# A change to a kernel

A Trainium2 kernel in raw Bass. Each change is traced through the code before it is run; then its result is given, and at the end why.

## The inputs

From the reference program:

~~~python
kernel_name = 'mk_flamingo_gated_d2_seqx_r4_423b48'
~~~

The reference program's inputs, by name, type and shape:

~~~text
x: float32 [8, 256, 512]
ctx_2048: float32 [8, 256, 512]
mask_BxS2_bk0: bool [8, 256]
g_xattn: float32 [2]
g_ffn: float32 [2]
L0_xattn_ssm_kernel: float32 [32, 512]
L0_xattn_D: float32 [32]
L0_ffn_w1: float32 [1408, 512]
L0_ffn_w2: float32 [1408, 512]
L0_ffn_w3: float32 [512, 1408]
L1_ffn_w1: float32 [2048, 512]
L1_ffn_w2: float32 [2048, 512]
L1_ffn_w3: float32 [512, 2048]
~~~

## The kernel

This version passes the check below. Parts that the changes do not touch are left out, as marked.

~~~python
from contextlib import ExitStack
import concourse.bass as bass
from concourse import mybir
ALU = mybir.AluOpType
ACT = mybir.ActivationFunctionType
F32 = mybir.dt.float32
BF16 = mybir.dt.bfloat16
FP16 = mybir.dt.float16
U8 = mybir.dt.uint8
AX = mybir.AxisListType
P = 128
MAGIC = 1.5 * 2.0 ** 23
QMAX = 127.0
# ... lines 14 to 16 left out
USCALE = 256.0
GSIZE = 64
def at(v, off, dims):
    return bass.AP(v.tensor, v.offset + off, [v.ap[0]] + dims)
def flamingo_two_layers(nc, xc, cx, ctxt_in, ctx_in, mask, g_xattn, g_ffn, taps_in, dskip, a_w, b_w, out):
    NT = xc.shape[0]
    L = xc.shape[2]
    B, C = ctx_in.shape[0], ctx_in.shape[1]
    H = taps_in.shape[0]
    E = C // H
    LB = L // P
    HALVES = C // P
    FA = a_w.shape[2] // LB
    FB = b_w.shape[2] // LB
    JA, JB = FA // P, FB // P
    G = 2
    NP = 36
# ... lines 34 to 37 left out
    TAP = taps_in.shape[1]
    AW = LB * FA
    AC = AW // 4
    BCH = 1024
    NBC = 3 * LB * FB // BCH
    PERW = NBC // 3
    NCB = FB // 512
    NGX, NGH = L // GSIZE, FB // GSIZE
    SC = 1.0 / float(L) ** 0.5
    CA = [(0, 512), (512, 512), (1024, 384)]
    UPA = [(2, 3), (0, 1), (4, 5)]
    CONV_ORDER = (2, 3, 0, 1)
    assert L == 512 and C == 256 and E == 8 and B == 8 and NT == H // G == B * HALVES and FA == 1408 and FB == 2048
    with ExitStack() as ctx:
        def sb(name, shape, dt=F32):
            return ctx.enter_context(nc.sbuf_tensor(name, shape, dt))
        def sem(name):
            return ctx.enter_context(nc.semaphore(name))
        x_sb = sb("x_sb", [P, NT, L])
        ident = sb("ident", [P, P])
        ones = sb("ones", [P, P])
        magic = sb("magic", [P, 2])
        gates = sb("gates", [P, 4])
# ... lines 61 to 66 left out
        neg_half = sb("neg_half", [P, 1])
        a_abs = sb("a_abs", [P, 3, 4])
        b_abs = sb("b_abs", [P, 3, PERW])
        tot = sb("tot", [P, 8])
        a_mean = sb("a_mean", [P, 4])
        a_inv = sb("a_inv", [P, 4])
# ... lines 73 to 82 stand in the diff
        R_B = R_F + 10240
        R_M = R_B + 12288
        SPACE = R_M + 4608
        arena = sb("phase_space", [P, SPACE])
        def view(off, shape, dt=F32):
            n = 1
            for s in shape:
                n *= s
            words = n if dt == F32 else n // 2
            v = arena[:, off:off + words]
            if dt != F32:
                v = v.bitcast(dt)
            if len(shape) == 1:
                return v
            names = "abcd"[:len(shape)]
            return v.rearrange(f"p ({' '.join(names)}) -> p {' '.join(names)}", **dict(zip(names, shape)))
# ... lines 99 to 104 left out
        prod = [[view(R_F + (2 * k + hh) * 32 * SLOTS, [32 * SLOTS]) for hh in range(G)] for k in range(2)]
# ... lines 106 to 112 stand in the diff
        fa_ti = [view(R_F + 2816 + k * FA // 2, [FA], BF16) for k in range(2)]
        fa_hT = [view(R_F + 4224 + k * FA // 2, [JA, P], BF16) for k in range(2)]
        fa_s = [view(R_F + 5632 + k * 512, [512]) for k in range(2)]
# ... lines 116 to 132 left out
        fb_h = [view(R_F + k * FB, [FB]) for k in range(2)]
        fb_s = [view(R_F + 4096 + k * 512, [512]) for k in range(2)]
        fb_xh = [view(R_F + 5120 + k * L, [L]) for k in range(2)]
        fb_gx = [view(R_F + 6144 + k * 4 * NGX, [4, NGX]) for k in range(2)]
        fb_gh = [view(R_F + 6208 + k * 4 * NGH, [4, NGH]) for k in range(2)]
# ... lines 138 to 144 left out
        def bank(i):
            return psum[:, i, :]
        def bank4(i):
            return psum[:, i, :].rearrange("p (k c) -> p k c", k=4)
        kpad = nc.dram_tensor("kpad", [H, TAP], F32, kind="Internal").ap()
        x2d = nc.dram_tensor("x_between", [HALVES, B, P, L], F32, kind="Internal").ap()
        out_t = out.rearrange("b (u p) l -> (b u) p l", p=P)
        s_gate = sem("gates_loaded")
# ... lines 153 to 158 stand in the diff
        s_tanh = sem("gates_done")
        s_xl = [sem(f"x_loaded{i}") for i in range(NT)]
        s_cx = [sem(f"context_loaded{i}") for i in range(2)]
        s_tp = [sem(f"toeplitz_loaded{i}") for i in range(2)]
# ... lines 163 to 166 left out
        s_qc = sem("conv_x_copied")
        s_kv = sem("pairs_ready")
        s_y = sem("conv_summed")
        s_prod = sem("products_ready")
        s_fold = sem("products_folded")
# ... lines 172 to 174 left out
        s_sq = sem("squares_ready")
        s_res = sem("heads_reduced")
# ... lines 177 to 199 left out
        f_r = sem("a_residual_done")
        f_st = [sem(f"x_stored{i}") for i in range(2)]
        s_b = [sem(f"b_weight_loaded{i}") for i in range(2)]
        s_bs = sem("b_weight_signed")
        s_ba = sem("b_weight_summed")
# ... lines 205 to 220 left out
        t_red = sem("b_sums_reduced")
        t_tot = sem("b_totals")
        t_fac = sem("b_factors")
        g_xn = sem("g_x_normed")
        g_x = sem("g_x_scale_steps")
# ... lines 226 to 233 left out
        g_h = sem("g_h_done")
        h_x = sem("g_h_steps")
        h_q = sem("h_rounded")
        h_u = sem("h_dequantised")
# ... lines 238 to 243 stand in the diff
        def ln_sums(dve, stage, n):
            nc.vector.bn_stats(ln_bn[:, stage, n % 2, :], x_sb[:, n, :]).then_inc(s_ln[stage], 1)
# ... lines 246 to 252 left out
        def ln_root(pool, stage, n):
            pool.wait_ge(s_ln[stage], 4 * n + 4)
            nc.gpsimd.tensor_tensor(ln_rs[:, stage, n:n + 1], ln_ve[:, stage, n:n + 1], neg_half[:, :], ALU.pow
                                    ).then_inc(s_rs[stage], 1)
# ... lines 257 to 269 left out
        with nc.Block() as block:
            @block.sync
            def _(sp):
                def load_context(n):
                    if n >= 2:
                        sp.wait_ge(s_kv, n - 1)
                        sp.wait_ge(s_sq, n - 1)
                    sp.dma_start(cx_sb[n % 2], cx[n]).then_inc(s_cx[n % 2], 16)
                def load_x(n):
                    sp.dma_start(x_sb[:, n, :], xc[n]).then_inc(s_xl[n], 16)
# ... lines 280 to 286 stand in the diff
                    if w == 2:
# ... lines 288 to 309 left out
                def load_b(j):
                    if j < 2:
                        sp.wait_ge(s_rt, NT)
                        sp.wait_ge(s_prod, 2 * NT)
                    else:
                        sp.wait_ge(s_ba, j - 1)
                    sp.dma_start(b_in[j % 2], b_w[j // PERW][:, (j % PERW) * BCH:(j % PERW + 1) * BCH]
                                 ).then_inc(s_b[j % 2], 16)
                def load_rows(b):
                    if b == 0:
                        sp.wait_ge(s_y, 2 * NT)
                    sp.dma_start(ctxT[:, b, :, :].rearrange("p l c -> p (l c)"), ctxt_in[b]).then_inc(c_ctx[b], 16)
                def load_memory(b):
                    if b == 0:
                        sp.wait_ge(f_up, 3 * NT)
                    if b == 2:
# ... lines 326 to 339 stand in the diff
                    if n + 2 < NT:
# ... lines 341 to 345 left out
                    if n + 2 < NT:
                        load_toeplitz(n + 2)
                    if n >= NT - 2:
                        turn_x(n + 2 - NT)
# ... lines 350 to 357 stand in the diff
                        sp.wait_ge(s_r0, NT)
                        sp.dma_start(mask_u8, mask.rearrange("b c -> (b c)").rearrange("(a n) -> a n", a=1)
# ... lines 360 to 383 stand in the diff
                    sp.wait_ge(g_hi, n + 1)
                    sp.wait_ge(g_lo, n + 1)
                    if n >= 2:
                        sp.wait_ge(g_up, n * NCB - NCB)
                    sp.dma_start_transpose(fb_qT[k].rearrange("p a k c -> p (a k) c"),
                                           fb_qp[k].rearrange("p a l -> p (a l)")).then_inc(g_xT[k], 16)
                def fb_turn_hidden(n, half):
                    k = n % 2
                    sp.wait_ge(h_hi, n * 4 + 2 * half + 2)
                    sp.wait_ge(h_lo, n * 4 + 2 * half + 2)
# ... lines 394 to 398 left out
                    for part in range(2):
                        sp.dma_start_transpose(fb_hT[k][:, part, half * JB // 2:(half + 1) * JB // 2, :],
# ... lines 401 to 407 stand in the diff
                    for half in range(2):
                        fb_turn_hidden(n, half)
            @block.gpsimd
            def _(pool):
                def pairs(n):
                    k = n % 2
                    pool.wait_ge(s_cx[k], 16 * (n // 2 + 1))
                    if n >= 2:
                        pool.wait_ge(s_y, 2 * n - 2)
                    rows = LB * G * B
# ... lines 418 to 423 left out
                def conv_offset(n):
                    pool.wait_ge(s_rs[0], n + 1)
                    nc.gpsimd.tensor_tensor(ln_off[:, n:n + 1], ln_nm[:, 0, n:n + 1], ln_rs[:, 0, n:n + 1], ALU.mult
                                            ).then_inc(s_off, 1)
# ... lines 428 to 462 left out
                def b_norm(n):
                    ln_root(pool, 3, n)
# ... lines 465 to 471 stand in the diff
                nc.gpsimd.memset(magic[:, 1:2], -MAGIC).then_inc(s_const, 1)
# ... lines 473 to 483 stand in the diff
                    if n + 1 < NT:
# ... lines 485 to 498 left out
                for t in range(NT + 1):
# ... lines 500 to 509 left out
                    if t == 4:
                        pool.wait_ge(c_mk, 16)
                        nc.gpsimd.tensor_scalar(at_neg, mask_u8.rearrange("p (b c) -> p b c", b=B), -1.0, -NEG,
                                                ALU.add, ALU.mult).then_inc(c_neg, 1)
                    if t >= NT - 2 and t < NT:
                        c_norm(t - (NT - 2))
                for i in range(NT):
                    if i + 2 < NT:
                        c_norm(i + 2)
                    if i == 6:
                        b_norm(0)
                    if i == 8:
                        b_norm(1)
                for n in range(NT):
                    if n + 2 < NT:
                        b_norm(n + 2)
                    pool.wait_ge(g_r, n + 1)
                    pool.dma_start(out_t[(n % B) * HALVES + n // B], x_sb[:, n, :]).then_inc(g_st[n % 2], 16)
                for k in range(2):
                    pool.wait_ge(g_st[k], 16 * (NT // 2))
            @block.tensor
# ... lines 531 to 542 stand in the diff
                    pe.wait_ge(s_prod, freed)
                    for lb in range(LB):
                        last = nc.tensor.transpose(bank4(to)[:, lb, :], res[n % 3][:, lb, :], ident[:, :])
                    last.then_inc(s_rt, 1)
                def conv_block(n, hh, lo):
                    for li in range(lo + 1):
                        last = nc.tensor.matmul(at(bank(4 * hh + lo), 0, [[64, B], [1, NP]]),
# ... lines 550 to 570 stand in the diff
                        w = TOT_STEP[n]
                        pe.wait_ge(s_red, w + 1)
                        nc.tensor.matmul(bank(4)[:, w:w + 1], ones[:, :], tot[:, w:w + 1], start=True, stop=True
                                         ).then_inc(s_tot, 1)
                    for lo in CONV_ORDER:
# ... lines 576 to 579 left out
                        last = conv_block(n, 1, lo)
# ... lines 581 to 595 left out
                def a_down_product(t):
                    pe.wait_ge(f_hT[t % 2], 16 * (t // 2 + 1))
                    if t >= 2:
                        pe.wait_ge(f_r, t - 1)
                    else:
                        pe.wait_ge(s_re, NT - 1 + t)
                    for c in range(JA):
                        last = nc.tensor.matmul(bank(6 + t % 2), fa_hT[t % 2][:, c, :], a_wT[2][:, c, :],
                                                start=(c == 0), stop=(c == JA - 1))
                    last.then_inc(f_dn, 1)
# ... lines 606 to 645 left out
                def b_chunk(n, c):
# ... lines 647 to 656 left out
                    for w in range(2):
                        for kk in range(2 * LB):
                            last = nc.tensor.matmul(bank(2 * (m % 3) + w), fb_qT[n % 2][:, kk % 2, kk // 2, :],
                                                    b_wT[w][:, kk // 2, c * 512:(c + 1) * 512],
                                                    start=(kk == 0), stop=(kk == 2 * LB - 1))
                    last.then_inc(g_up, 1)
                def b_down(n):
                    k = n % 2
                    if n >= 2:
                        pe.wait_ge(g_r, n - 1)
# ... lines 667 to 673 stand in the diff
                            for part in range(2):
                                last = nc.tensor.matmul(bank(6 + k), fb_hT[k][:, part, c, :], b_wT[2][:, c, :],
# ... lines 676 to 683 stand in the diff
                    if t == 0:
# ... lines 685 to 688 left out
                    if t >= 2:
                        a_down_product(t - 2)
# ... lines 691 to 700 stand in the diff
                        c_turn_x(i + 1)
                    if i == 1:
# ... lines 703 to 711 stand in the diff
                turn_p(NT - 1)
                readout(NT - 2)
                b_chunk(0, 1)
                readout(NT - 1)
                for n in range(NT):
                    if n >= 1:
# ... lines 718 to 734 stand in the diff
                                         at(src, 0, [[E, G], [2 * E, LB * B], [1, 4]]), ACT.Copy).then_inc(s_qc, 1)
                def square(n):
                    act.wait_ge(s_cx[n % 2], 16 * (n // 2 + 1))
                    if n >= 2:
                        act.wait_ge(s_y, 2 * n - 2)
                    kv_k = kv[n % 2].rearrange("p l g c -> p (l g c)")
                    nc.scalar.activation(at(kv_k, 0, [[NP, LB * G * B], [1, E]]),
                                         at(cx_sb[n % 2], 0, [[EX, LB * G * B], [1, E]]), ACT.Square).then_inc(s_sq, 1)
                def norm_q(n):
                    act.wait_ge(s_off, n + 1)
                    if n >= 2:
                        act.wait_ge(s_xt, n - 1)
                    nc.scalar.activation(xh_c[n % 2], x_sb[:, n, :], ACT.Identity, bias=ln_off[:, n:n + 1],
                                         scale=ln_rs[:, 0, n:n + 1]).then_inc(s_xh, 1)
# ... lines 749 to 785 left out
                def sign_b(j):
                    act.wait_ge(s_b[j % 2], 16 * (j // 2 + 1))
                    nc.scalar.activation(chunk_of(b_flat, j, BCH), b_in[j % 2], ACT.Sign).then_inc(s_bs, 1)
                    act.wait_ge(s_bs, j + 1)
                    nc.scalar.activation(b_in[j % 2], b_in[j % 2], ACT.Abs,
                                         accum_out=b_abs[:, j // PERW, j % PERW:j % PERW + 1]).then_inc(s_ba, 1)
# ... lines 792 to 805 left out
                def copy_p(i):
# ... lines 807 to 809 left out
                    nc.scalar.activation(at_pT[i % 2], bank4(4)[:, 0:HALVES, :], ACT.Copy).then_inc(c_pe, 1)
                def fb_round_x(n):
                    act.wait_ge(g_x, 8 * n + 8)
                    nc.scalar.activation(fb_q[n % 2], fb_q[n % 2], ACT.Identity, bias=magic[:, 0:1]).then_inc(g_q, 1)
                def fb_high_x(n):
                    act.wait_ge(g_u, n + 1)
                    if n >= 2:
# ... lines 817 to 822 stand in the diff
                act.dma_start(gates[:, 2:4], g_ffn.rearrange("(a n) -> a n", a=1).to_broadcast([P, 2])
# ... lines 824 to 835 stand in the diff
                for n in range(NT):
                    if n + 1 < NT:
                        copy_q(n + 1)
# ... lines 839 to 851 left out
                for t in range(NT):
# ... lines 853 to 857 left out
                        a_round_x(t + 3)
# ... lines 859 to 866 stand in the diff
                for i in range(NT):
                    softmax(i)
                    if i >= 1:
                        copy_p(i - 1)
# ... lines 871 to 882 stand in the diff
                    if c == 0:
# ... lines 884 to 893 stand in the diff
# ... lines 894 to 899 left out
# ... lines 900 to 905 stand in the diff
                    for half in range(2):
                        round_h(n, half)
# ... lines 908 to 910 left out
            def _(dve):
                def products(n, hh):
                    dve.wait_ge(s_y, 2 * n + hh + 1)
                    dve.wait_ge(s_qc, n + 1)
# ... lines 915 to 921 stand in the diff
                                            at(q, 0, [[EX, rows], [1, 4], [1, E]]), ALU.mult)
                    nc.vector.tensor_tensor(at(y, NP, [[64, rows], [E, 3], [1, E]]), at(y, E, [[64, rows], [E, 3], [1, E]]),
                                            at(q, 0, [[EX, rows], [0, 3], [1, E]]), ALU.mult)
                    nc.vector.tensor_tensor(at(pr, 32, [[SLOTS, rows], [4, 2], [1, 4]]),
                                            at(y, 32, [[64, rows], [0, 2], [1, 4]]),
                                            at(q, 4, [[EX, rows], [4, 2], [1, 4]]), ALU.mult).then_inc(s_fold, 1)
                    dve.wait_ge(s_fold, 2 * n + hh + 1)
                    side = at(pr, 1, [[SLOTS, rows], [9, 3], [1, E]])
                    nc.vector.tensor_tensor(side, side, at(y, NP, [[64, rows], [E, 3], [1, E]]), ALU.add).then_inc(s_prod, 1)
                def fold_heads(n, hh):
                    dve.wait_ge(s_prod, 2 * n + hh + 1)
                    pr = prod[n % 2][hh]
                    rows = LB * B
                    nc.vector.tensor_tensor(at(pr, 0, [[SLOTS, rows], [1, 16]]), at(pr, 0, [[SLOTS, rows], [1, 16]]),
                                            at(pr, 16, [[SLOTS, rows], [1, 16]]), ALU.add).then_inc(s_fold2, 1)
# ... lines 937 to 943 left out
                def a_scale_x(t):
                    k = t % 4
                    dve.wait_ge(f_xn, t + 1)
                    nc.vector.tensor_reduce(sm[:, k, 0:1], fa_xh[t % 2], AX.X, ALU.max, apply_absolute_value=True
                                            ).then_inc(f_xs, 1)
                    dve.wait_ge(f_xs, 4 * t + 1)
                    nc.vector.tensor_scalar(sm[:, k, 1:2], sm[:, k, 0:1], TINY, 1.0 / QMAX, ALU.max, ALU.mult
                                            ).then_inc(f_xs, 1)
                    dve.wait_ge(f_xs, 4 * t + 2)
                    nc.vector.reciprocal(sm[:, k, 2:3], sm[:, k, 1:2]).then_inc(f_xs, 1)
                    nc.vector.tensor_scalar(sm[:, k, 3:5], a_mean[:, 0:2], sm[:, k, 1:2], None, ALU.mult
                                            ).then_inc(f_xs, 1)
                def a_product(t, c):
# ... lines 957 to 964 stand in the diff
                                                   fa_s[m % 2][:, 0:w], ALU.mult, ALU.mult).then_inc(f_h, 1)
# ... lines 966 to 976 left out
                def a_residual(t):
                    dve.wait_ge(f_dn, t + 1)
                    dve.wait_ge(f_hs, 4 * t + 4)
                    nc.vector.scalar_tensor_tensor(x_sb[:, t, :], bank(6 + t % 2), sm[:, t % 4, 8:9], x_sb[:, t, :],
                                                   ALU.mult, ALU.add).then_inc(f_r, 1)
# ... lines 982 to 1008 left out
                def group_scales(src, gx, sm_k, s_steps, base):
# ... lines 1010 to 1015 left out
                    nc.vector.tensor_reduce(sm_k[0], gx[:, 1, :], AX.X, ALU.max).then_inc(s_steps, 1)
                    dve.wait_ge(s_steps, base + 3)
                    nc.vector.tensor_scalar(gx[:, 2, :], gx[:, 2, :], QMAX, None, ALU.mult).then_inc(s_steps, 1)
# ... lines 1019 to 1021 left out
                    nc.vector.tensor_scalar(gx[:, 3, :], gx[:, 1, :], sm_k[1], USCALE, ALU.mult, ALU.mult
                                            ).then_inc(s_steps, 1)
# ... lines 1024 to 1036 stand in the diff
                    k = n % 2
                    dve.wait_ge(g_q, n + 1)
                    dve.wait_ge(g_x, 8 * n + 7)
                    nc.vector.scalar_tensor_tensor(grouped(fb_q[k]), grouped(fb_q[k]), MAGIC,
                                                   spread(fb_gx[k][:, 3, :], NGX), ALU.subtract, ALU.mult
                                                   ).then_inc(g_u, 1)
                def fb_low_x(n):
                    dve.wait_ge(g_hi, n + 1)
                    nc.vector.tensor_tensor(fb_qp[n % 2][:, 1, :], fb_q[n % 2], fb_qp[n % 2][:, 0, :], ALU.subtract
                                            ).then_inc(g_lo, 1)
                def fb_product(n, c):
# ... lines 1048 to 1060 stand in the diff
                    for half in range(2):
                        cols, gr = slice(half * FB // 2, (half + 1) * FB // 2), slice(half * NGH // 2, (half + 1) * NGH // 2)
                        nc.vector.tensor_tensor(grouped(fb_t[k][:, cols]), grouped(fb_h[k][:, cols]),
                                                spread(fb_gh[k][:, 2, gr], NGH // 2), ALU.mult).then_inc(h_x, 1)
                def deq_h(n, half):
                    k = n % 2
                    dve.wait_ge(h_q, n * 2 + half + 1)
# ... lines 1068 to 1071 left out
                def low_h(n, g):
                    dve.wait_ge(h_hi, n * 4 + g + 1)
# ... lines 1074 to 1089 stand in the diff
                        a_weight_mean(TOT_STEP[n])
                    fold_heads(n, 0)
# ... lines 1092 to 1094 left out
                        nc.vector.reciprocal(a_inv[:, w:w + 1], a_mean[:, w:w + 1]).then_inc(s_mean, 1)
# ... lines 1096 to 1101 stand in the diff
                    if n + 1 in TOT_STEP:
# ... lines 1103 to 1119 stand in the diff
                    if t >= NT - 3:
# ... lines 1121 to 1124 left out
                    if t == 8:
                        dve.wait_ge(c_mk, 16)
                        nc.vector.tensor_reduce(valid[:, :], mask_u8.rearrange("p (b c) -> p b c", b=B), AX.X, ALU.max
# ... lines 1128 to 1137 stand in the diff
                        weight(i - 1)
                    if i == 1:
                        a_residual(NT - 1)
                    if i + 3 < NT:
# ... lines 1142 to 1163 stand in the diff
                c_residual(NT - 2)
                b_stats(NT - 3)
                c_residual(NT - 1)
                b_stats(NT - 2)
# ... lines 1168 to 1176 stand in the diff
                    fb_product(n, 2)
                    if 1 <= n < NT - 1:
# ... lines 1179 to 1191 stand in the diff
    import concourse.bacc as bacc
    from concourse.bass_utils import run_bass_kernel_spmd
    x, c = np.asarray(inputs["x"]), np.asarray(inputs["ctx_2048"])
    B, C, L = x.shape
# ... lines 1196 to 1207 left out
        rows = [w.reshape(-1, L // P, P).transpose(2, 1, 0).reshape(P, -1) for w in (w1, w2)]
# ... lines 1209 to 1220 left out
~~~

## The check

Each version is built for the chip and then run in the instruction-level simulator with its race detector on. The run must end, and the outputs must be finite and agree with the reference within bounds. A version can fail by a data race, a semaphore race, a deadlock, NaN or inf, wrong values, a read of memory that it has not written, or a refusal by the build. The simulator fills memory that was never written with NaN and refuses most reads of bytes that still belong to an earlier tile.

## Change 1, to the kernel above

~~~diff
--- before.py
+++ after.py
@@ -73,10 +73,11 @@
         a_down = sb("a_down", [P, 1])
         b_fac = sb("b_fac", [P, 4])
         d_sb = sb("d_sb", [H, 1])
+        d_first = sb("d_first", [P, 2 * G])
         valid = sb("valid", [P, B])
         sm = sb("a_scalars", [P, 4, 12])
         asm = sb("attention_scalars", [P, 4, 4])
-        fb_sm = sb("b_scalars", [P, 2, 8])
+        fb_sm = sb("b_scalars", [P, 4, 8])
         R_A = 0
         R_C = 8448
         R_F = R_C + 8192
@@ -106,7 +107,7 @@
         toep = [view(R_C + 2 * NKV + 2 * NCX + k * G * L, [G, L]) for k in range(2)]
         w_in = [view(R_B + k * AW, [AW]) for k in range(2)]
         xh_c = [view(R_B + 2 * AW + k * L, [L]) for k in range(2)]
-        q_ext = [view(R_M + k * 768, [G, 384]) for k in range(2)]
+        q_ext = [view(off, [G, 384]) for off in (R_M, R_M + 768, R_F + 5120)]
         res = [view(R_M + 1536 + k * L, [LB, P]) for k in range(3)]
         rt = [view(R_M + 3072 + k * L, [L]) for k in range(2)]
         fa_h = [view(R_F + k * FA, [FA]) for k in range(2)]
@@ -153,6 +154,8 @@
         s_dk = sem("d_loaded")
         s_kin = sem("taps_loaded")
         s_dadd = sem("d_folded")
+        s_dfirst = sem("d_first_loaded")
+        s_tfix = sem("toeplitz_d_added")
         s_kpad = sem("taps_stored")
         s_id = sem("identity_zeroed")
         s_const = sem("constants_set")
@@ -238,6 +241,7 @@
         h_hi = sem("h_high")
         h_lo = sem("h_low")
         h_T = [[sem(f"h_transposed{i}_{half}") for half in range(2)] for i in range(2)]
+        g_ds = sem("g_down_scaled")
         g_dn = sem("g_down_done")
         g_r = sem("g_residual_done")
         g_st = [sem(f"stored{i}") for i in range(2)]
@@ -280,7 +284,9 @@
                 def load_toeplitz(n):
                     if n >= 2:
                         sp.wait_ge(s_y, 2 * n - 2)
-                    rows = kpad[n * G:n * G + G, :]
+                    if n == 2:
+                        sp.wait_ge(s_kpad, 16)
+                    rows = (kpad if n >= 2 else taps_in)[n * G:n * G + G, :]
                     sp.dma_start(toep[n % 2], bass.AP(rows.tensor, rows.offset, [[1, P], [TAP, G], [1, L]])
                                  ).then_inc(s_tp[n % 2], 16)
                 def load_weight(w, j):
@@ -326,14 +332,13 @@
                         sp.wait_ge(f_r, NT)
                     sp.dma_start(at_mem[b], ctx_in[b].rearrange("(u p) l -> p u l", p=P)).then_inc(c_mem[b], 16)
                 load_context(0)
+                load_toeplitz(0)
                 load_x(0)
                 load_x(1)
                 load_context(1)
+                load_toeplitz(1)
                 load_x(2)
-                sp.wait_ge(s_kpad, 16)
-                load_toeplitz(0)
                 load_x(3)
-                load_toeplitz(1)
                 for n in range(NT):
                     if n + 4 < NT:
                         load_x(n + 4)
@@ -350,8 +355,6 @@
                 for t in range(NT + 1):
                     if t < NT - 2:
                         turn_x(t + 2)
-                    if t < B:
-                        load_rows(t)
                     if t >= 1:
                         turn_hidden(t - 1)
                     if t == 2:
@@ -360,24 +363,28 @@
                                      .to_broadcast([P, B * C])).then_inc(c_mk, 16)
                     if t >= 3:
                         store_between(t - 3)
-                    if 2 <= t < NT - 1:
-                        load_b(t - 2)
+                    if t % 2 == 0 and t < NT:
+                        load_rows(t // 2)
+                    if t % 2 == 1 and 3 <= t < NT - 1:
+                        load_b((t - 3) // 2)
                     if 12 <= t < NT:
                         reload(2 * t - 24)
                         reload(2 * t - 23)
                 load_memory(0)
                 load_memory(1)
+                load_b(6)
+                load_b(7)
                 store_between(NT - 2)
                 store_between(NT - 1)
                 for b in range(2, B):
                     load_memory(b)
                     reload(B + b - 2)
-                    if b >= 3:
-                        load_b(NT - 6 + b)
+                    if b >= 4:
+                        load_b(b + 4)
                 reload(NT - 2)
-                load_b(NT + 2)
+                load_b(12)
                 reload(NT - 1)
-                for j in range(NT + 3, NBC):
+                for j in range(13, 2 * PERW):
                     load_b(j)
                 def fb_turn_x(n):
                     k = n % 2
@@ -401,7 +408,10 @@
                                                fb_tp[k][:, part, half * FB // 2:(half + 1) * FB // 2]
                                                ).then_inc(h_T[k][half], 16)
                 fb_turn_x(0)
+                load_b(2 * PERW)
                 fb_turn_x(1)
+                for j in range(2 * PERW + 1, NBC):
+                    load_b(j)
                 for n in range(NT):
                     if 1 <= n < NT - 1:
                         fb_turn_x(n + 1)
@@ -465,7 +475,6 @@
                     if n >= 2:
                         pool.wait_ge(g_x, 8 * (n - 2) + 8)
                     ln_norm(pool, 3, n, fb_xh[n % 2], g_xn)
-                nc.gpsimd.memset(neg_half[:, :], -0.5).then_inc(s_const, 1)
                 nc.gpsimd.memset(ident[:, :], 0.0).then_inc(s_id, 1)
                 nc.gpsimd.memset(ones[:, :], 1.0).then_inc(s_const, 1)
                 nc.gpsimd.memset(magic[:, 0:1], MAGIC).then_inc(s_const, 1)
@@ -473,11 +482,10 @@
                 pool.wait_ge(s_id, 1)
                 nc.gpsimd.affine_select(out=ident[:, :], in_=ident[:, :], compare_op=ALU.not_equal, fill=1.0,
                                         base=0, pattern=[[-1, P]], channel_multiplier=1).then_inc(s_const, 1)
+                nc.gpsimd.memset(neg_half[:, :], -0.5).then_inc(s_const, 1)
                 pool.wait_ge(s_const, 5)
-                ln_root(pool, 0, 0)
-                conv_offset(0)
                 pairs(0)
-                for n in (1, 2):
+                for n in range(3):
                     ln_root(pool, 0, n)
                     conv_offset(n)
                 for n in range(NT):
@@ -531,12 +539,11 @@
             def _(pe):
                 def turn_q(n):
                     pe.wait_ge(s_xh, n + 1)
-                    if n >= 1:
+                    if n >= 2:
                         pe.wait_ge(s_qc, n)
-                    if n >= 2:
                         pe.wait_ge(s_prod, 2 * n - 3)
                     for lb in range(LB):
-                        last = nc.tensor.transpose(bank4(0)[:, lb, :], xh_c[n % 2][:, lb * P:lb * P + P], ident[:, :])
+                        last = nc.tensor.transpose(bank4(4 if n == 1 else 0)[:, lb, :], xh_c[n % 2][:, lb * P:lb * P + P], ident[:, :])
                     last.then_inc(s_xt, 1)
                 def turn_result(n, to, freed):
                     pe.wait_ge(s_res, 2 * n + 2)
@@ -550,21 +557,38 @@
                                                 toep[n % 2][:, hh, (lo - li) * P:(lo - li + 1) * P],
                                                 kv[n % 2][:, li, hh, :], start=(li == 0), stop=(li == lo))
                     return last
+                def first_conv():
+                    pe.wait_ge(s_kv, 1)
+                    pe.wait_ge(s_sq, 1)
+                    pe.wait_ge(s_tfix, 2)
+                    conv_block(0, 0, 3)
+                    conv_block(0, 0, 2)
+                    turn_q(0)
+                    conv_block(0, 0, 1)
+                    pe.wait_ge(s_qc, 1)
+                    conv_block(0, 0, 0).then_inc(s_y, 1)
+                    turn_q(1)
+                    conv_block(0, 1, 3)
+                    conv_block(0, 1, 2)
+                    conv_block(0, 1, 1)
+                    pe.wait_ge(s_qc, 2)
+                    conv_block(0, 1, 0).then_inc(s_y, 1)
                 def conv(n):
                     if n + 1 < NT:
                         turn_q(n + 1)
                     pe.wait_ge(s_kv, n + 1)
                     pe.wait_ge(s_sq, n + 1)
-                    pe.wait_ge(s_tp[n % 2], 16 * (n // 2 + 1))
-                    if n >= 1:
-                        pe.wait_ge(s_prod, 2 * n - 1)
+                    if n == 1:
+                        pe.wait_ge(s_tfix, 4)
+                    else:
+                        pe.wait_ge(s_tp[n % 2], 16 * (n // 2 + 1))
+                    pe.wait_ge(s_prod, 2 * n - 1)
                     for lo in CONV_ORDER:
                         if lo == 0 and n + 1 < NT:
                             pe.wait_ge(s_qc, n + 2)
                         last = conv_block(n, 0, lo)
                     last.then_inc(s_y, 1)
-                    if n >= 1:
-                        pe.wait_ge(s_prod, 2 * n)
+                    pe.wait_ge(s_prod, 2 * n)
                     if n >= 2:
                         turn_result(n - 2, 5, 2 * n)
                     if n in TOT_STEP:
@@ -667,7 +691,7 @@
                     elif n == 0:
                         pe.wait_ge(c_r, NT)
                     else:
-                        pe.wait_ge(t_fac, 1)
+                        pe.wait_ge(t_fac, 2)
                     for half in range(2):
                         pe.wait_ge(h_T[k][half], 32 * (n // 2 + 1))
                         for c in range(half * JB // 2, (half + 1) * JB // 2):
@@ -676,8 +700,8 @@
                                                         start=(c == 0 and part == 0), stop=(c == JB - 1 and part == 1))
                     last.then_inc(g_dn, 1)
                 pe.wait_ge(s_const, 5)
-                turn_q(0)
-                for n in range(NT):
+                first_conv()
+                for n in range(1, NT):
                     conv(n)
                 for t in range(NT):
                     pe.wait_ge(f_xT[t % 4], 16 * (t // 4 + 1))
@@ -691,10 +715,11 @@
                     if t < 2:
                         turn_result(NT - 2 + t, 6 + t, 2 * NT)
                 c_turn_x(0)
-                a_down_product(NT - 2)
                 c_turn_x(1)
                 for i in range(NT):
                     scores(i)
+                    if i == 0:
+                        a_down_product(NT - 2)
                     if i >= 1:
                         turn_p(i - 1)
                     if 1 <= i < NT - 1:
@@ -703,9 +728,10 @@
                         a_down_product(NT - 1)
                     if i >= 2:
                         readout(i - 2)
-                    if i == NT - 1:
+                    if i == NT - 2:
                         pe.wait_ge(t_red, 1)
-                        nc.tensor.matmul(bank(7)[:, 0:3], ones[:, :], tot[:, 4:7], start=True, stop=True).then_inc(t_tot, 1)
+                        pe.wait_ge(f_r, NT)
+                        nc.tensor.matmul(bank(7)[:, 0:2], ones[:, :], tot[:, 4:6], start=True, stop=True).then_inc(t_tot, 1)
                 pe.wait_ge(g_xT[0], 16)
                 pe.wait_ge(s_bs, NBC)
                 b_chunk(0, 0)
@@ -718,17 +744,22 @@
                         pe.wait_ge(g_xT[n % 2], 16 * (n // 2 + 1))
                     for c in range(2 if n == 0 else 0, NCB):
                         b_chunk(n, c)
-                    if n >= 1:
-                        b_down(n - 1)
+                    if n == 1:
+                        pe.wait_ge(t_red, 2)
+                        pe.wait_ge(t_fac, 1)
+                        nc.tensor.matmul(bank(7)[:, 2:3], ones[:, :], tot[:, 6:7], start=True, stop=True).then_inc(t_tot, 1)
+                    if n >= 2:
+                        b_down(n - 2)
+                b_down(NT - 2)
                 b_down(NT - 1)
             @block.scalar
             def _(act):
                 def copy_q(n):
                     act.wait_ge(s_xt, n + 1)
-                    if n >= 2:
-                        act.wait_ge(s_prod, 2 * n - 2)
-                    src = bank(0)
-                    dst = q_ext[n % 2].rearrange("p g c -> p (g c)")
+                    if n >= 3:
+                        act.wait_ge(s_fold, 2 * n - 4)
+                    src = bank(4 if n == 1 else 0)
+                    dst = q_ext[n % 3].rearrange("p g c -> p (g c)")
                     nc.scalar.activation(at(dst, 0, [[384, G], [EX, LB * B], [1, E]]),
                                          at(src, 0, [[E, G], [2 * E, LB * B], [1, E]]), ACT.Copy)
                     nc.scalar.activation(at(dst, E, [[384, G], [EX, LB * B], [1, 4]]),
@@ -817,6 +848,8 @@
                         act.wait_ge(g_xT[n % 2], 16 * (n // 2))
                     nc.scalar.activation(fb_qp[n % 2][:, 0, :], fb_q[n % 2], ACT.Copy).then_inc(g_hi, 1)
                 act.dma_start(kp_sb, taps_in).then_inc(s_kin, 16)
+                act.dma_start(d_first[:, :], dskip[0:2 * G].rearrange("(a n) -> a n", a=1).to_broadcast([P, 2 * G])
+                              ).then_inc(s_dfirst, 16)
                 act.dma_start(d_sb[:, :], dskip.rearrange("(h a) -> h a", a=1)).then_inc(s_dk, 16)
                 act.dma_start(gates[:, 0:2], g_xattn.rearrange("(a n) -> a n", a=1).to_broadcast([P, 2])
                               ).then_inc(s_gate, 16)
@@ -824,12 +857,12 @@
                               ).then_inc(s_gate, 16)
                 act.wait_ge(s_dadd, 1)
                 act.dma_start(kpad[:, :], kp_sb).then_inc(s_kpad, 16)
+                square(0)
+                norm_q(0)
+                norm_q(1)
+                copy_q(0)
                 act.wait_ge(s_gate, 32)
                 nc.scalar.activation(gates[:, :], gates[:, :], ACT.Tanh).then_inc(s_tanh, 1)
-                norm_q(0)
-                square(0)
-                norm_q(1)
-                copy_q(0)
                 act.wait_ge(s_tanh, 1)
                 act.wait_ge(s_const, 5)
                 act.wait_ge(s_kpad, 16)
@@ -859,8 +892,8 @@
                     a_silu(t, 2)
                     if t < 2:
                         copy_result(NT - 2 + t, 6 + t)
-                    if t >= 3:
-                        sign_b(t - 3)
+                    if t % 2 == 1 and t >= 5:
+                        sign_b((t - 5) // 2)
                 a_round_h(NT - 1)
                 c_copy_x(0)
                 c_copy_x(1)
@@ -871,12 +904,12 @@
                     if 2 <= i + 1 < NT:
                         if i + 1 >= 2:
                             c_copy_x(i + 1)
-                    if i == 10 or i == 13:
-                        fb_round_x((i - 10) // 3)
-                    if i == 11 or i == 14:
-                        fb_high_x((i - 10) // 3)
-                    if i >= 3 and NT - 6 + i < NBC:
-                        sign_b(NT - 6 + i)
+                    if 11 <= i < 13:
+                        fb_round_x(i - 11)
+                    if 13 <= i < 15:
+                        fb_high_x(i - 13)
+                    if 3 <= i < 13:
+                        sign_b(i + 3)
                 def fb_silu(n, c):
                     m = NCB * n + c
                     act.wait_ge(g_up, m + 1)
@@ -884,10 +917,10 @@
                         act.wait_ge(g_us, n + 1)
                     if m >= 2:
                         act.wait_ge(g_h, m - 1)
-                    nc.scalar.activation(fb_s[m % 2], bank(2 * (m % 3)), ACT.Silu, scale=fb_sm[:, n % 2, 2:3]
+                    nc.scalar.activation(fb_s[m % 2], bank(2 * (m % 3)), ACT.Silu, scale=fb_sm[:, n % 4, 2:3]
                                          ).then_inc(g_si, 1)
                 def round_h(n, half):
-                    act.wait_ge(h_x, n * 10 + 9 + half)
+                    act.wait_ge(h_x, n * 9 + 8 + half)
                     cols = fb_t[n % 2][:, half * FB // 2:(half + 1) * FB // 2]
                     nc.scalar.activation(cols, cols, ACT.Identity, bias=magic[:, 0:1]).then_inc(h_q, 1)
                 def high_h(n, g):
@@ -900,6 +933,8 @@
                 for n in range(NT):
                     for c in range(NCB):
                         fb_silu(n, c)
+                        if n < 2:
+                            sign_b(2 * PERW + NCB * n + c)
                         if c == 2 and 1 <= n < NT - 1:
                             fb_round_x(n + 1)
                             fb_high_x(n + 1)
@@ -915,7 +950,7 @@
                     if n >= 2:
                         dve.wait_ge(s_res, 2 * n - 3 + hh)
                     y = psum[:, 4 * hh:4 * hh + 4, :].rearrange("p l c -> p (l c)")
-                    q = q_ext[n % 2][:, hh, :]
+                    q = q_ext[n % 3][:, hh, :]
                     pr = prod[n % 2][hh]
                     rows = LB * B
                     nc.vector.tensor_tensor(at(pr, 0, [[SLOTS, rows], [E, 4], [1, E]]), at(y, 0, [[64, rows], [1, 32]]),
@@ -957,8 +992,10 @@
                     c0, w = CA[c]
                     m = 3 * t + c
                     dve.wait_ge(f_si, m + 1)
-                    if t < 2 and c == 0:
-                        dve.wait_ge(s_res, 2 * NT - 2 + 2 * t)
+                    if t == 0 and c == 0:
+                        dve.wait_ge(s_res, 2 * NT - 2)
+                    if t == 1 and c == 0:
+                        dve.wait_ge(s_res, 2 * NT)
                     if t >= 2 and c == 0:
                         dve.wait_ge(f_ti, t - 1)
                     nc.vector.scalar_tensor_tensor(fa_h[t % 2][:, c0:c0 + w], bank(UPA[c][1])[:, 0:w], sm[:, t % 4, 4:5],
@@ -1024,13 +1061,13 @@
                 def fb_scale_x(n):
                     k = n % 2
                     dve.wait_ge(g_xn, n + 1)
-                    group_scales(fb_xh[k], fb_gx[k], (fb_sm[:, k, 0:1], fb_sm[:, k, 1:2]), g_x, 8 * n)
+                    group_scales(fb_xh[k], fb_gx[k], (fb_sm[:, n % 4, 0:1], fb_sm[:, n % 4, 1:2]), g_x, 8 * n)
                     if n >= 2:
                         dve.wait_ge(g_hi, n - 1)
                     nc.vector.tensor_tensor(grouped(fb_q[k]), grouped(fb_xh[k]), spread(fb_gx[k][:, 2, :], NGX), ALU.mult
                                             ).then_inc(g_x, 1)
                 def fb_up_scales(n):
-                    k = n % 2
+                    k = n % 4
                     nc.vector.tensor_scalar(fb_sm[:, k, 2:4], b_fac[:, 0:2], fb_sm[:, k, 0:1], None, ALU.mult
                                             ).then_inc(g_us, 1)
                 def fb_deq_x(n):
@@ -1048,13 +1085,11 @@
                     m = NCB * n + c
                     dve.wait_ge(g_si, m + 1)
                     nc.vector.scalar_tensor_tensor(fb_h[n % 2][:, c * 512:(c + 1) * 512], bank(2 * (m % 3) + 1),
-                                                   fb_sm[:, n % 2, 3:4], fb_s[m % 2], ALU.mult, ALU.mult).then_inc(g_h, 1)
+                                                   fb_sm[:, n % 4, 3:4], fb_s[m % 2], ALU.mult, ALU.mult).then_inc(g_h, 1)
                 def scale_h(n):
                     k = n % 2
                     dve.wait_ge(g_h, n * NCB + NCB)
-                    group_scales(fb_h[k], fb_gh[k], (fb_sm[:, k, 4:5], fb_sm[:, k, 5:6]), h_x, n * 10)
-                    nc.vector.tensor_scalar(fb_sm[:, k, 6:7], fb_sm[:, k, 4:5], b_fac[:, 2:3], None, ALU.mult
-                                            ).then_inc(h_x, 1)
+                    group_scales(fb_h[k], fb_gh[k], (fb_sm[:, n % 4, 4:5], fb_sm[:, n % 4, 5:6]), h_x, n * 9)
                     if n >= 2:
                         dve.wait_ge(h_hi, n * 4 - 4)
                         dve.wait_ge(h_lo, n * 4 - 4)
@@ -1074,16 +1109,30 @@
                     nc.vector.tensor_tensor(fb_tp[n % 2][:, 1, g * 512:(g + 1) * 512], fb_t[n % 2][:, g * 512:(g + 1) * 512],
                                             fb_tp[n % 2][:, 0, g * 512:(g + 1) * 512], ALU.subtract).then_inc(h_lo, 1)
                 def b_residual(n):
+                    nc.vector.tensor_tensor(fb_sm[:, n % 4, 6:7], fb_sm[:, n % 4, 4:5], b_fac[:, 2:3], ALU.mult
+                                            ).then_inc(g_ds, 1)
+                    dve.wait_ge(g_ds, n + 1)
                     dve.wait_ge(g_dn, n + 1)
-                    dve.wait_ge(h_x, n * 10 + 8)
-                    nc.vector.scalar_tensor_tensor(x_sb[:, n, :], bank(6 + n % 2), fb_sm[:, n % 2, 6:7], x_sb[:, n, :],
+                    nc.vector.scalar_tensor_tensor(x_sb[:, n, :], bank(6 + n % 2), fb_sm[:, n % 4, 6:7], x_sb[:, n, :],
                                                    ALU.mult, ALU.add).then_inc(g_r, 1)
+                def fold_first_d(n):
+                    dve.wait_ge(s_tp[n], 16)
+                    for hh in range(G):
+                        diag = toep[n][:, hh, 0:P]
+                        nc.vector.scalar_tensor_tensor(diag, at(ident[:, :], P - 1, [[-1, P]]),
+                                                       d_first[:, n * G + hh:n * G + hh + 1], diag, ALU.mult, ALU.add
+                                                       ).then_inc(s_tfix, 1)
                 dve.wait_ge(s_dk, 16)
                 dve.wait_ge(s_kin, 16)
                 nc.vector.tensor_tensor(kp_sb[:, P - 1:P], kp_sb[:, P - 1:P], d_sb[:, :], ALU.add).then_inc(s_dadd, 1)
+                dve.wait_ge(s_dfirst, 16)
+                dve.wait_ge(s_const, 4)
+                fold_first_d(0)
                 for n in range(3):
                     dve.wait_ge(s_xl[n], 16)
                     ln_sums(dve, 0, n)
+                    if n == 1:
+                        fold_first_d(1)
                 for n in range(NT):
                     products(n, 0)
                     if n in TOT_STEP:
@@ -1096,6 +1145,8 @@
                     if n + 3 < NT:
                         dve.wait_ge(s_xl[n + 3], 16)
                         ln_sums(dve, 0, n + 3)
+                    if n >= NT - 3:
+                        a_scale_x(n + 3 - NT)
                     if n >= NT - 4:
                         a_stats(n + 4 - NT)
                     products(n, 1)
@@ -1103,17 +1154,20 @@
                         w = TOT_STEP[n + 1]
                         dve.wait_ge(s_wa, 4 * w + 4)
                         nc.vector.tensor_reduce(tot[:, w:w + 1], a_abs[:, w, :], AX.X, ALU.add).then_inc(s_red, 1)
-                    fold_heads(n, 1)
-                    if n >= NT - 3:
-                        a_scale_x(n + 3 - NT)
+                    if n < NT - 1:
+                        fold_heads(n, 1)
                 dve.wait_ge(s_tanh, 1)
                 nc.vector.tensor_tensor(a_down[:, :], a_mean[:, 2:3], gates[:, 2:3], ALU.mult).then_inc(s_tanh, 1)
                 dve.wait_ge(s_tanh, 2)
                 for t in range(NT):
                     a_product(t, 0)
+                    if t == 0:
+                        a_product(0, 1)
+                        fold_heads(NT - 1, 1)
                     if t < NT - 3:
                         a_scale_x(t + 3)
-                    a_product(t, 1)
+                    if t >= 1:
+                        a_product(t, 1)
                     if t < NT - 4:
                         a_stats(t + 4)
                     a_product(t, 2)
@@ -1128,10 +1182,11 @@
                                                 ).then_inc(c_val, 1)
                         dve.wait_ge(c_val, 1)
                         nc.vector.tensor_scalar(valid[:, :], valid[:, :], gates[:, 1:2], None, ALU.mult).then_inc(c_val, 1)
-                a_residual(NT - 2)
                 dve.wait_ge(c_val, 2)
                 for i in range(NT):
                     masked(i)
+                    if i == 0:
+                        a_residual(NT - 2)
                     if i >= 3:
                         c_residual(i - 3)
                     if i >= 1:
@@ -1142,22 +1197,22 @@
                         c_stats(i + 3)
                     if i >= 4:
                         b_stats(i - 4)
-                    if i == 10 or i == 13:
-                        fb_scale_x((i - 10) // 3)
-                    if i == 11 or i == 14:
-                        fb_deq_x((i - 10) // 3)
-                    if i == 12 or i == 15:
-                        fb_low_x((i - 10) // 3)
-                    if i == NT - 2:
-                        dve.wait_ge(s_ba, NBC)
-                        nc.vector.tensor_reduce(tot[:, 4:7], b_abs[:, :, :], AX.X, ALU.add).then_inc(t_red, 1)
-                dve.wait_ge(t_tot, 1)
-                nc.vector.tensor_scalar(b_fac[:, 0:3], bank(7)[:, 0:3], 1.0 / (FB * L), 1.0 / (QMAX * USCALE),
-                                        ALU.mult, ALU.mult).then_inc(t_fac, 1)
-                dve.wait_ge(t_fac, 1)
-                nc.vector.tensor_tensor(b_fac[:, 2:3], b_fac[:, 2:3], gates[:, 3:4], ALU.mult).then_inc(t_fac, 1)
-                fb_up_scales(0)
-                fb_up_scales(1)
+                    if 10 <= i < 12:
+                        fb_scale_x(i - 10)
+                    if 12 <= i < 14:
+                        fb_deq_x(i - 12)
+                    if 14 <= i < 16:
+                        fb_low_x(i - 14)
+                    if i == NT - 3:
+                        dve.wait_ge(s_ba, 2 * PERW)
+                        nc.vector.tensor_reduce(tot[:, 4:6], b_abs[:, 0:2, :], AX.X, ALU.add).then_inc(t_red, 1)
+                    if i == NT - 1:
+                        dve.wait_ge(t_tot, 1)
+                        nc.vector.tensor_scalar(b_fac[:, 0:2], bank(7)[:, 0:2], 1.0 / (FB * L), 1.0 / (QMAX * USCALE),
+                                                ALU.mult, ALU.mult).then_inc(t_fac, 1)
+                        dve.wait_ge(t_fac, 1)
+                        fb_up_scales(0)
+                        fb_up_scales(1)
                 c_residual(NT - 3)
                 weight(NT - 1)
                 b_stats(NT - 4)
@@ -1168,9 +1223,16 @@
                 b_stats(NT - 1)
                 for n in range(NT):
                     fb_product(n, 0)
-                    if n >= 2:
-                        b_residual(n - 2)
+                    if n >= 3:
+                        b_residual(n - 3)
                     fb_product(n, 1)
+                    if n == 2:
+                        dve.wait_ge(t_tot, 2)
+                        nc.vector.tensor_scalar(b_fac[:, 2:3], bank(7)[:, 2:3], 1.0 / (FB * L), 1.0 / (QMAX * USCALE),
+                                                ALU.mult, ALU.mult).then_inc(t_fac, 1)
+                        dve.wait_ge(t_fac, 2)
+                        nc.vector.tensor_tensor(b_fac[:, 2:3], b_fac[:, 2:3], gates[:, 3:4], ALU.mult).then_inc(t_fac, 1)
+                        dve.wait_ge(t_fac, 3)
                     if 1 <= n < NT - 1:
                         fb_scale_x(n + 1)
                         fb_up_scales(n + 1)
@@ -1179,13 +1241,16 @@
                         fb_deq_x(n + 1)
                         fb_low_x(n + 1)
                     fb_product(n, 3)
+                    if n == 1:
+                        dve.wait_ge(s_ba, NBC)
+                        nc.vector.tensor_reduce(tot[:, 6:7], b_abs[:, 2, :], AX.X, ALU.add).then_inc(t_red, 1)
                     scale_h(n)
                     for half in range(2):
                         deq_h(n, half)
                     for g in range(4):
                         low_h(n, g)
-                b_residual(NT - 2)
-                b_residual(NT - 1)
+                for n in range(NT - 3, NT):
+                    b_residual(n)
 _INS = ["ctx_2048", "mask_BxS2_bk0", "g_xattn", "g_ffn"]
 def kernel(**inputs):
     import numpy as np
~~~

### Trace

1. Hunks in order.
- Buffers: `d_first` is added, `fb_sm` grows from 2 to 4 slots, and `q_ext` gains a third slot at `R_F + 5120`.
- Semaphores: `s_dfirst`, `s_tfix` and `g_ds` are added.
- SP: tiles 0 and 1 of `toep` load from `taps_in`; loads of `ctxT` and `b_in` are rescheduled.
- Pool: the `neg_half` memset moves behind `affine_select`, and `pairs(0)` goes first.
- PE: `turn_q(1)` uses bank 4; `first_conv` is added; `b_down` lags by one more trip; the totals matmul splits into columns 0:2 and 2:3 of bank 7.
- ACT: start order changes; `copy_q` waits on `s_fold`; `sign_b` is rescheduled, with its last third inside the `fb_silu` loop.
- DVE: `fold_first_d` is added; `a_scale_x`, `fold_heads(NT-1, 1)`, `fb_*` and `b_residual` move; the `b_abs` reduction splits.

2. Constants: NT = H // G = 16, PERW = 3·4·2048/1024/3 = 8, NBC = 24, NCB = 4. New space is 16 bytes for `d_first` and 64 for `fb_sm` per partition, too small to sum.

3. Does `q_ext[2]` collide? It covers words `R_F+5120` to `R_F+5888`. Slots up to 39 of a `prod` row are used (`at(pr, 32, ... [4, 2], [1, 4])`); with SLOTS = 40, `prod` ends at 4·32·40 = 5120. The definition of SLOTS is left out. `fa_s[0]` (5632 to 6144) and `fa_hT[1]` (4928 to 5632) overlap the slot later. Its last user is n = 14, and `conv(15)` waits `s_prod` 30, so `products(14, 1)` has finished before PE issues the up products that `a_silu` needs. Reuse within the phase: `copy_q(3)` waits `s_fold` 2, raised by the last reader of q in `products(0, 1)`. Closed on the printed lines.

4. Is the D term right? `toep[p, hh, j]` holds tap p+j, and the D tap is P-1, so j = P-1-p. `at(ident[:, :], P - 1, [[-1, P]])` reads ident column P-1-j, which is 1 exactly there. The head index is `n * G + hh`, matching `rows`. The step is -1 along the free dimension, in SBUF on VectorE. `s_const` 4 is raised by `affine_select`, the fourth of Pool's increments. For n = 2 the source is `kpad`, behind `sp.wait_ge(s_kpad, 16)` and `s_y` 2. Whether `kp_sb` shares bytes with `toep` stands in left-out lines.

5. `first_conv` banks: 3, 2, then `turn_q(0)` into 0, then 1; `s_qc` 1 before bank 0 is rewritten. `turn_q(1)` writes bank 4; then 7, 6, 5; `s_qc` 2 before bank 4 is rewritten. `copy_q(1)` reads `bank(4 if n == 1 else 0)`. `turn_q(2)` waits `s_qc` 2 and `s_prod` 1, which frees bank 0 from `products(0, 0)`.

Can the start stall? PE needs `s_tfix` 2, which needs `s_tp[0]` 16 (second SP instruction, no wait), `s_dfirst` and `s_const` 4. ACT's `norm_q(0)` needs `ln_sums(0)`, which follows `fold_first_d(0)` on DVE. Nothing there waits for PE, so it starts.

6. `fold_heads(NT-1, 1)` now follows `a_product(0, 1)`. `fa_h[0]` covers 0 to 1408, over `prod[0]`, whose reductions count to `s_res` 30 = 2·NT-2, the wait kept. `fa_h[1]` (1408 to 2816) touches `prod[1][0]` as well and waits `s_res` 32. The pending fold reads `prod[1][1]`, 3840 to 5120, which `fa_h[0]` does not reach. Safe.

7. `load_b` indices: odd t from 3 to 13 give 0..5; then 6, 7; b = 4..7 give 8..11; then 12; 13..15; 16 after `fb_turn_x(0)`; 17..23 after `fb_turn_x(1)`. `sign_b` indices: odd t from 5 to 15 give 0..5; i = 3..12 give 6..15; the last loop gives `2 * PERW + NCB * n + c`, so 16..19 for n = 0 and 20..23 for n = 1. Both sequences cover 0..23 once.

The waits in the middle: `load_b(8)` needs `s_ba` 7, from `sign_b(6)` at i = 3; by then SP has issued memories 0..4 and reloads up to 10. `load_b(15)` needs `s_ba` 14, from `sign_b(13)` at i = 10. The first 16 chunks flow.

8. Totals: DVE at i = 13 waits `s_ba` 16, met by `sign_b(15)` at i = 12, and raises `t_red` to 1. PE at i = 14 forms columns 0:2. DVE at i = 15 reads them and raises `t_fac` to 1. Consistent so far.

9. Who else needs all 24 chunks? After `readout(NT - 3)`, PE's unchanged lines are `pe.wait_ge(g_xT[0], 16)`, `pe.wait_ge(s_bs, NBC)`, `b_chunk(0, 0)`. The second wait is for `s_bs` ≥ 24. The only printed increment of `s_bs` is the Sign activation in `sign_b`, once per j; its own `act.wait_ge(s_bs, j + 1)` fixes the count at j+1 after chunk j. When ACT leaves the attention loop, j = 15 is done and `s_bs` = 16.

Could ACT supply the remaining eight? Its next loop runs `fb_silu(n, c)` first and then `if n < 2: sign_b(2 * PERW + NCB * n + c)`. `fb_silu(0, 0)` begins with `act.wait_ge(g_up, m + 1)`, that is `g_up` ≥ 1. `g_up` is raised by `last.then_inc(g_up, 1)` at the end of `b_chunk`. The first such call stands behind PE's wait for `s_bs` 24. Thus PE waits for `sign_b(16)` to `sign_b(23)`, and ACT waits for `b_chunk(0, 0)`.

10. Does any other path break the circle? SP has `load_b(16)` and `load_b(17)` issued; `load_b(18)` waits `s_ba` 17, from `sign_b(16)`, so it stops too. DVE stops at `fb_product(0, 0)`, which needs `g_si`. Each engine's program runs in order, so `sign_b(16)` cannot pass the blocked `fb_silu(0, 0)`. PE's queue, by the Trainium skill's TensorE page, pulls only weight loads ahead, with matmuls in program order, so `b_chunk(0, 0)` cannot pass the wait. Even one freed chunk would not bring 24.

11. Remaining places, briefly. `tot[:, 6:7]` at n = 1 waits `s_ba` 24 on DVE after `fb_product(1, 3)`, which would require `sign_b(23)`, just after `fb_silu(1, 3)`: no circle of its own. `fb_sm` with four slots and `b_residual(n - 3)`: at n = 3 slot 0 is read before `fb_up_scales(4)` rewrites it. `h_x` has 9 steps per n, and `round_h` waits `n * 9 + 8 + half`, consistent.

12. Weighing: steps 3 to 8 leave no fault on the printed lines. Step 9 is a circular wait between PE and ACT met on every schedule at the start of the second feed-forward part, since the wait stayed at NBC while the last eight sign chunks moved behind its result. The forecast is that the run never ends.

Verdict before the run: it deadlocks (chance of passing: 3 in 100).

### Result

The version deadlocked.

~~~text
DeadlockException: Deadlock detected!
simulate(): machine quiescent with 10 timeline(s) still parked — deadlock:
  Core 0: ACT waits for PE, PE waits for ACT.
  Core 0: ACT is stuck at I-5324 (EventSemaphore, just before kernel.py:841): probs_transposed (Sem221) is 15 and must be >= 16. PE I-2931 (Matmult, kernel.py:657) would add 1, but comes 19 instructions after I-2911, where PE is stuck.
  Core 0: PE is stuck at I-2911 (EventSemaphore, just before kernel.py:683): b_weight_signed (Sem193) is 16 and must be >= 24. ACT I-5330 (Activation, kernel.py:819) would add 1, but comes 5 instructions after I-5324, where ACT is stuck; 7 more instructions would add to it.
  Core 0: SP is stuck at I-369 (DMACopy, kernel.py:322): b_weight_summed (Sem194) is 16 and must be >= 17. ACT I-5332 (Activation, kernel.py:821) would add 1, but comes 6 instructions after I-5324, where ACT is stuck; 7 more instructions would add to it.
  Core 0: DVE is stuck at I-7253 (TensorScalarPtr, kernel.py:1041): readout_done (Sem223) is 14 and must be >= 15. PE I-2936 (Matmult, kernel.py:667) would add 1, but comes 22 instructions after I-2911, where PE is stuck; 1 more instruction would add to
~~~

## Trying a fix

Step 9 found it: PE's `s_bs` stands at 16 and must reach 24. The message stops ACT earlier, at I-5324, with Sem221 at 15 of 16. The first chunks read only `b_wT[0]` and `b_wT[1]`, so the wait needs `2 * PERW`; `t_red` 2 guards `b_wT[2]`.

~~~diff
--- before.py
+++ after.py
@@ -734,5 +734,5 @@
                         nc.tensor.matmul(bank(7)[:, 0:2], ones[:, :], tot[:, 4:6], start=True, stop=True).then_inc(t_tot, 1)
                 pe.wait_ge(g_xT[0], 16)
-                pe.wait_ge(s_bs, NBC)
+                pe.wait_ge(s_bs, 2 * PERW)
                 b_chunk(0, 0)
                 turn_p(NT - 1)
~~~

Chunk 15 is signed at i = 12, so PE passes and ACT can sign chunks 16 to 23 during n = 0 and 1. `b_down(0)` comes after PE's wait for `t_red` 2, which follows `s_ba` 24, so the third weight is complete there. The risk is in left-out placements: `b_in` now lives beside the `fb_*` buffers, and an overlap hidden by the deadlock would show as a race. The printed waits otherwise close. Chance of passing: 85 in 100.

The patched version deadlocked.

~~~text
DeadlockException: Deadlock detected!
simulate(): machine quiescent with 16 timeline(s) still parked — deadlock:
  Core 0: DVE waits for PL, PL waits for DVE.
  Core 0: DVE is stuck at I-7381 (TensorReduce, kernel.py:1047): g_x_normed (Sem22
~~~

### A second try, on top of the first

PE and ACT are gone from the printed circle: the first fault is cured, and one it hid now shows. The message is cut inside the semaphore's name and gives no counts. DVE's wait is on `g_xn`. Recounted, `fb_scale_x(3)` at n = 2 needs `g_xn` 4, from `b_norm(3)`. Pool issues that in trip 1 of its last loop, after trip 0's wait for `g_r` 1. The change moved `b_residual(0)`, which raises it, to n = 3 on DVE through `b_residual(n - 3)`; before, it ran at n = 2 ahead of `fb_scale_x(3)`. A repair must let Pool normalise one tile further ahead: `b_norm(2)` before the loop and `b_norm(n + 3)` inside. Restoring `b_residual(n - 2)` would undo the intended lag. PE's `b_down(n)` wait for `g_r` n-1 already fits it.

~~~diff
--- before.py
+++ after.py
@@ -529,7 +529,8 @@
                     if i == 8:
                         b_norm(1)
+                b_norm(2)
                 for n in range(NT):
-                    if n + 2 < NT:
-                        b_norm(n + 2)
+                    if n + 3 < NT:
+                        b_norm(n + 3)
                     pool.wait_ge(g_r, n + 1)
                     pool.dma_start(out_t[(n % B) * HALVES + n // B], x_sb[:, n, :]).then_inc(g_st[n % 2], 16)
~~~

`fb_scale_x(n + 1)` now needs `b_norm(n + 1)` from Pool trip n-2, which follows `g_r` n-2, raised by `b_residual(n - 3)` earlier in the same DVE trip. The two `fb_xh` slots stay guarded by the `g_x` wait in `b_norm`, and all 16 tiles are normalised once. The risk left is a race or a third wait in left-out lines, such as the reuse of `fb_hT` or the placement of `b_in`. Chance of passing: 85 in 100.

The patched version passed the check.

The passing run confirms both edits together and shows that no third circular wait or race remained in it; it was not run on a chip. The first try's "The printed waits otherwise close" was false: the circle of `g_xn` and `g_r` stood on printed lines. Its remark on where `b_in` lies guesses at left-out lines. The patches cure both faults and give up no part of the change; the run of the first patch tested the `s_bs` edit alone.

## Why change 1 failed

The rule comes from the code: a wait ahead of the work that releases its own increments cannot be met. In the first kernel PE's wait for all 24 signs was met, because `sign_b(NT - 6 + i)` reached chunk 23 at i = 13, inside the attention loop.

The second fault follows the same rule through a lag. Pool may run only as far ahead as its `g_r` wait permits, and DVE must raise that count before it asks for the next normalised tile. Before the change `b_residual(n - 2)` ran ahead of `fb_scale_x(n + 1)` in the same trip, which fitted Pool's lead of two tiles. With `b_residual(n - 3)` the lead has to be at least three.

`b_wT[2]` stays guarded: PE's wait for `t_red` 2 at n == 1 comes before `b_down(0)`, and DVE raises that count only after `s_ba` reaches NBC.

A chip would hang too (not run): the Trainium skill's page on hangs names unsatisfiable semaphore waits as a cause.

The trace in hindsight. The forecast of a deadlock was right, and step 9 decided it with `s_bs` 16 where PE needs 24. The trace missed a second deadlock. Step 11 checked `b_residual(n - 3)` for the slots of `fb_sm` but not for `g_r`, on which Pool's last loop waits.

Two stops were misplaced. Step 10's "DVE stops at `fb_product(0, 0)`, which needs `g_si`" is false: DVE stops earlier, at `readout_done` 14 of 15, likely in `c_residual(NT - 2)`. Its "blocked `fb_silu(0, 0)`", like step 9's "ACT waits for `b_chunk(0, 0)`", is not where ACT stops: ACT parks before it, at `probs_transposed` 15 of 16, likely in `copy_p(NT - 1)`. The `g_up` circle is real, but lies behind that one.

Step 10's SP stop, `load_b(18)` at `s_ba` 17, agrees with the message. The waits behind the ACT and DVE stops are in left-out lines. Step 3 rested on SLOTS = 40, whose definition is left out.

The first hang already settles that the start does not stall. The pass of the patched version bears out steps 3 to 8, which found no fault.

To carry over. When production of a counted semaphore is moved later in one engine's program, recheck each wait for that count on other engines: where a wait needs the moved increments, what is queued behind it, here the last `turn_p`, the first `b_chunk` and Pool's `b_norm(3)`, must not be needed by the moved producer or by anything that runs ahead of it on its engine.
